# A change to a kernel

A Trainium2 kernel in raw Bass. Each change is traced through the code before it is run; then its result is given, and at the end why.

## The inputs

From the reference program:

~~~python
kernel_name = 'mk_xattn_ffn_d2_seqx_r8_188b6d'
~~~

The reference program's inputs, by name, type and shape:

~~~text
x: float32 [4, 256, 256]
itok_BxS_13_99985: int32 [4, 256]
ctx_2048: float32 [4, 256, 256]
L0_ffn_Wq: float32 [256, 256]
L0_ffn_Wk: float32 [256, 256]
L0_ffn_Wv: float32 [256, 256]
L0_ffn_Wo: float32 [256, 256]
L0_ffn_w_ln1: float32 [256]
L0_ffn_w_ln2: float32 [256]
L0_ffn_Wr: float32 [8, 256]
L0_ffn_Wg: float32 [8, 512, 256]
L0_ffn_Wu: float32 [8, 512, 256]
L0_ffn_Wd: float32 [8, 256, 512]
L1_xattn_w: float32 [256]
L1_xattn_u: float32 [256]
L1_ffn_w1: float32 [1024, 256]
L1_ffn_w2: float32 [256, 1024]
~~~

## The kernel

This version passes the check below. Parts that the changes do not touch are left out, as marked.

~~~python
import concourse.bass as bass
from concourse import mybir
from contextlib import ExitStack
def mixed_block_kernel(nc, x, ids, ctx_t, wqkv_t, wo_t, wr_t, wexp, ln1, ln2, decay, decay_row, bonus, w1_t, w2_t, out):
    F = mybir.dt.float32
    R = mybir.dt.float32r
    BF = mybir.dt.bfloat16
    I32 = mybir.dt.int32
    U32 = mybir.dt.uint32
    ALU = mybir.AluOpType
    ACT = mybir.ActivationFunctionType
    AX = mybir.AxisListType.X
    P = 128
    D = 256
    KC = D // P
    N = x.shape[0]
    NT = N // P
    B = 4
    S = N // B
    TB = S // P
    NE_A = ctx_t.shape[1]
    H = 16
# ... lines 23 to 31 left out
    EPS = 1e-5
    MAGIC = 12582912.0
    BIG = 1e30
    ctx = ExitStack()
    with ctx:
        base = ctx.enter_context(ExitStack())
        def sb(scope, name, shape, dt=F):
            return scope.enter_context(nc.sbuf_tensor(name, shape, dt))
        def sem(name):
            return ctx.enter_context(nc.semaphore(name))
        x_sb = sb(base, "x_sb", [P, NT, D])
# ... lines 43 to 50 left out
        ident = sb(base, "ident", [P, P])
        ident_b = sb(base, "ident_b", [P, P], BF)
        earlier = sb(base, "earlier", [P, P], BF)
# ... lines 54 to 106 left out
        wmean = sb(base, "wmean", [P, 2])
# ... lines 108 to 115 left out
        RING = 3
# ... lines 117 to 142 left out
        scope_b = ExitStack()
        q_pack1 = sb(scope_b, "q_pack1", [P, H // 2, S], R)
# ... lines 145 to 151 stand in the diff
        if CLEAR > 0:
            clear = sb(scope_b, "clear", [P, CLEAR])
        q_pack0 = sb(scope_b, "q_pack0", [P, H // 2, S], R)
        k_pack0 = sb(scope_b, "k_pack0", [P, H // 2, S], R)
# ... lines 156 to 158 left out
        o_t = sb(scope_e, "o_t", [P, H // 4, S])
# ... lines 160 to 164 left out
        scope_b.close()
# ... lines 166 to 177 left out
        scope_m.close()
        scope_w.close()
# ... lines 180 to 185 stand in the diff
        e_now = sb(scope_c, "e_now", [P, 2, KC, S])
# ... lines 187 to 200 stand in the diff
        qk_dram = nc.dram_tensor("qk_dram", (B, 2, 2, P, KC * S), F, kind="Internal").ap()
        xn_dram = nc.dram_tensor("xn_dram", (N, D), F, kind="Internal").ap()
# ... lines 203 to 208 left out
        in_expert = [sem(f"in_expert{i}") for i in range(RING)]
# ... lines 210 to 215 left out
        rstd_in = [sem(f"rstd_in{i}") for i in range(5)]
# ... lines 217 to 237 left out
        a_y01 = sem("a_y01")
        a_y_in = sem("a_y_in")
# ... lines 240 to 245 left out
        b_lo = sem("b_lo")
        parts_out = [sem(f"parts_out{b}") for b in range(B)]
        pack_in = [sem(f"pack_in{b}") for b in range(B)]
# ... lines 249 to 251 left out
        s_done = sem("s_done")
        max_done = sem("max_done")
        nm_tr = sem("nm_tr")
        nm_row = sem("nm_row")
        nm_in = [sem(f"nm_in{b}") for b in range(B)]
        st_done = sem("st_done")
# ... lines 258 to 264 left out
        ep_htc = sem("ep_htc")
# ... lines 266 to 303 left out
        c_ev = sem("c_ev")
        c_pq = sem("c_pq")
# ... lines 306 to 313 stand in the diff
        d_up = sem("d_up")
        d_gelu = sem("d_gelu")
        d_gr = sem("d_gr")
# ... lines 317 to 319 left out
        d_out = sem("d_out")
        out_done = [sem(f"out_done{i}") for i in range(2)]
        block = ctx.enter_context(nc.Block())
# ... lines 323 to 338 stand in the diff
            b, hp = m // HP, m % HP
            return b - 1 if b >= 1 and hp == at else None
        def quad_at(m):
            g = m // 2 - 1
# ... lines 343 to 349 stand in the diff
            return bank[KEY_BANK[b]][:, :].rearrange("p (k t) -> p k t", k=KC)
        @block.sync
        def _(sp):
            xv = x.rearrange("(i p) d -> p i d", p=P)
            sp.dma_start(x_sb[:, 0:2, :], xv[:, 0:2, :]).then_inc(in_x[0], 16)
            sp.dma_start(ctx_sb[:, :, :], ctx_t.rearrange("(k p) e f -> p k (e f)", p=P)).then_inc(in_ctx, 16)
            sp.dma_start(ids_sb[:, :], ids).then_inc(in_small, 16)
            sp.dma_start(x_sb[:, 2:NT, :], xv[:, 2:NT, :]).then_inc(in_x[1], 16)
            for dst, src in ((ln1_sb, ln1), (ln2_row, ln2.to_broadcast([P, D])), (decay_sb, decay), (w_row, decay_row), (bonus_sb, bonus)):
                sp.dma_start(dst[:, :], src).then_inc(in_small, 16)
            sp.dma_start(wqkv[:, :, :], wqkv_t.rearrange("(k p) n -> p k n", p=P)).then_inc(in_attn_w, 16)
            sp.dma_start(wo[:, :, :], wo_t.rearrange("(k p) n -> p k n", p=P)).then_inc(in_attn_w, 16)
            sp.dma_start(wr[:, :, :], wr_t.rearrange("(k p) n -> p k n", p=P)).then_inc(in_attn_w, 16)
            sp.dma_start(w1_raw.rearrange("p (k n) -> p k n", k=KC), w1_t.rearrange("k p n -> p k n")).then_inc(in_ffn_w, 16)
            sp.dma_start(w2_raw.rearrange("p (k n) -> p k n", k=FC), w2_t.rearrange("k p n -> p k n")).then_inc(in_ffn_w, 16)
            def load_expert(e):
                r = e % RING
                sp.dma_start(we_lo[:, r * WE:(r + 1) * WE].bitcast(F), wexp[e]).then_inc(in_expert[r], 16)
            for e in range(RING - 1):
                load_expert(e)
            def load_pack(b):
                sp.wait_ge(parts_out[b], 32)
                if b == 3:
                    sp.wait_ge(st_done, H)
                else:
                    sp.wait_ge(pack_ones, b + 1)
                for qk, pack, order in ((0, q_pack, (0, 1, 0)), (1, k_pack, (0, 0, 1))):
                    for odd in range(2):
                        for c, part in enumerate(order):
                            r0 = 64 * odd + HD * c
                            src = qk_dram[b, qk, part].rearrange("(o d c) (k n) -> o d (c k) n", o=2, d=HD, k=KC)[odd]
                            sp.dma_start(pack[b][r0:r0 + HD, :, :].bitcast(F), src).then_inc(pack_in[b], 16)
            def store_parts(b):
                for qk in range(2):
                    sp.wait_ge(b_lo, 2 * b + qk + 1)
                    sp.dma_start(qk_dram[b, qk].rearrange("l p (k n) -> p l k n", k=KC),
                                 qk_parts[:, qk, :, :, :].bitcast(F)).then_inc(parts_out[b], 16)
            def store_max(b):
                sp.wait_ge(nm_row, b + 1)
                for odd in range(2):
                    r0 = 64 * odd + 3 * HD
                    sp.dma_start(q_pack[b][r0:r0 + 1, :, :].bitcast(F), negmax_t[odd:H:2, :].bitcast(F)).then_inc(nm_in[b], 16)
            def store_x2(i):
                sp.wait_ge(ep_xn, i + 1)
                sp.dma_start(xn_dram[i * P:(i + 1) * P, :], x2_n[:, i % 2, :]).then_inc(xn_out[i % 2], 16)
# ... lines 395 to 402 left out
            store_max(1)
            load_pack(3)
# ... lines 405 to 415 stand in the diff
            for e in range(RING, NE):
                done = sp.value_load(incl_i[0:1, e - RING:e - RING + 1], min_val=0, max_val=NSLOT)
                sp.wait_ge(m_y, done + 1)
                load_expert(e)
            for i in range(NT):
                sp.wait_ge(d_out, i + 1)
                sp.dma_start(out[i * P:(i + 1) * P, :], x_out[:, i % 2, :]).then_inc(out_done[i % 2], 16)
            for u in range(2):
                sp.wait_ge(out_done[u], 16 * (NT // 2))
        @block.gpsimd
        def _(pool):
            g = nc.gpsimd
            chain = [0]
            def link(ins):
                chain[0] += 1
                ins.then_inc(pool_chain, 1)
                pool.wait_ge(pool_chain, chain[0])
            def rsqrt(kind, i):
                pool.wait_ge(stats_in[kind], i + 1)
                link(g.tensor_scalar(rs_tmp[:, kind, i, 0:1], mv[:, kind, i, 1:2], EPS, 1.0, ALU.add, ALU.mult))
                return g.tensor_tensor(rs[:, kind, i:i + 1], rs_tmp[:, kind, i, 0:1], neghalf[:, 0:1], ALU.pow)
# ... lines 437 to 440 left out
            for i in range(2):
                rsqrt(0, i).then_inc(rstd_in[0], 1)
# ... lines 443 to 449 left out
            for i in range(2, NT):
                rsqrt(0, i).then_inc(rstd_in[0], 1)
# ... lines 452 to 479 left out
            for i in range(NT):
                pool.wait_ge(a_y_in, i + 1)
                link(g.tensor_tensor(x_sb[:, i, :], x_sb[:, i, :], a_y[:, i % 2, 0, :], ALU.add))
                g.tensor_tensor(x_sb[:, i, :], x_sb[:, i, :], a_y[:, i % 2, 1, :], ALU.add).then_inc(a_x, 1)
# ... lines 484 to 486 left out
                g.tensor_tensor(rs_b[:, i, :], rs_tmp[:, 1, i, 0:2], neghalf[:, :], ALU.pow).then_inc(rstd_in[1], 1)
# ... lines 488 to 492 left out
            def split_expert(e):
                r = e % RING
                hi = we_hi[:, r * WE:(r + 1) * WE]
                lo = we_lo[:, r * WE:(r + 1) * WE]
                pool.wait_ge(in_expert[r], 16 * (e // RING + 1))
                link(g.tensor_scalar(hi, lo.bitcast(F), 1.0, 0.0, ALU.mult, ALU.add))
                g.tensor_tensor(lo, lo.bitcast(F), hi.bitcast(F), ALU.subtract).then_inc(split_done, 1)
            for m in range(NP + HP):
# ... lines 501 to 509 left out
                bt = ep_batch(m, EP_WO)
                if bt is not None:
                    tiles = slice(bt * TB, (bt + 1) * TB)
# ... lines 513 to 520 stand in the diff
            for s in range(NSLOT):
                if s >= GATHERS:
                    pool.wait_ge(xg_in[s % GATHERS], 16 * (s // GATHERS))
# ... lines 524 to 526 left out
            for e in range(RING, NE):
                split_expert(e)
            pool.wait_ge(stats_in[2], NT)
            for i in range(NT):
                g.tensor_tensor(x_sb[:, i, :], x_sb[:, i, :], res[:, i, :], ALU.add).then_inc(x12_in, 1)
# ... lines 532 to 541 left out
            def c_times_v(b):
                pool.wait_ge(c_e, b + 1)
                e = e_now[:, b % 2, :, :]
                link(g.tensor_scalar(e, e, E_MAX, 0.0, ALU.min, ALU.max))
# ... lines 546 to 561 stand in the diff
                rsqrt(3, i).then_inc(rstd_in[3], 1)
                if i + YB - 1 < NT:
                    gather(i + YB - 1)
                if i == 4:
                    c_times_v(0)
                if i == 5:
                    c_times_v(1)
            c_times_v(2)
# ... lines 570 to 584 stand in the diff
            act.wait_ge(in_ctx, 16)
            for k in range(KC):
                a.activation(ctx_hi[:, k, :], ctx_sb[:, k, :], ACT.Copy).then_inc(ctx_hi_in, 1)
            def a_first(i):
# ... lines 589 to 591 left out
                a.activation(a_hi[:, i % 2, :, :].rearrange("p k n -> p (k n)"), bank[4][:, 0:D],
                             ACT.Copy).then_inc(a_hi_in, 1)
            def a_share(i):
# ... lines 595 to 597 left out
                a.activation(a_u[:, i % 2, :], bank[0][:, 0:D], ACT.Copy, scale=emask[:, 0, i:i + 1]).then_inc(a_u0, 1)
            def a_shares2(i):
# ... lines 600 to 602 left out
                for e in range(2):
                    last = a.activation(a_y[:, i % 2, e, :], bank[2][:, e * D:(e + 1) * D], ACT.Copy,
                                        scale=emask[:, e, i:i + 1])
                last.then_inc(a_y01, 1)
            def b_turned(i):
                act.wait_ge(b_tr, i + 1)
                a.activation(h_t[:, :, i * P:(i + 1) * P], bank[6][:, 0:D].rearrange("p (k n) -> p k n", k=KC),
                             ACT.Copy).then_inc(b_ht, 1)
            def b_high(m):
# ... lines 612 to 615 left out
                a.activation(qk_parts[:, qk, 0, :, :], bank[7][:, :].rearrange("p (k n) -> p k n", k=KC),
                             ACT.Copy, scale=(HD ** -0.5 if qk == 0 else 1.0)).then_inc(b_hi, 1)
# ... lines 618 to 621 left out
            for i in range(NT):
# ... lines 623 to 629 left out
                a.activation(a_acthi[:, i % 2, :, :].rearrange("p k n -> p (k n)"), bank[5][:, 0:D],
                             ACT.Copy).then_inc(a_hi2_in, 1)
                if i + 1 < NT:
                    a_share(i + 1)
                if i + 2 < NT:
                    a_first(i + 2)
                a_shares2(i)
# ... lines 637 to 645 stand in the diff
                    act.wait_ge(av_done, H * (b - 1))
                if b < 2:
                    act.wait_ge(pack_ones, 5)
                a.activation(v_aug[:, b % 2, :, :, 0:HD],
                             bank[EP_X][:, :].rearrange("p (t h d) -> p t h d", t=TB, h=H), ACT.Copy).then_inc(b_vaug, 1)
            def nm_copy(b):
# ... lines 652 to 659 stand in the diff
                    for n in (2 * m, 2 * m + 1):
                        act.wait_ge(st_done, n + 1)
# ... lines 662 to 664 left out
                if m in NM_AT:
                    nm_copy(NM_AT[m])
                if m in P_AT:
                    b_high(P_AT[m])
                bt = ep_batch(m, EP_HT)
                if bt is not None:
                    act.wait_ge(ep_ht, bt + 1)
                    a.activation(ho_t[:, :, :, :].rearrange("p t k n -> p (t k n)"), bank[EP_Z][:, :], ACT.Copy)\
                        .then_inc(ep_htc, 1)
                bt = ep_batch(m, EP_XT)
# ... lines 675 to 683 left out
                if gidx is not None:
# ... lines 685 to 687 left out
                    a.activation(o_t[:, gidx % 4, :], bank[6][:, 0:S], ACT.Copy).then_inc(o_copied, 1)
            act.wait_ge(gate_d, 1)
            a.activation(gate[:, 1, :], gate[:, 0, :], ACT.Exp).then_inc(gate_e, 1)
            def m_xhigh(s):
# ... lines 692 to 694 left out
                a.activation(xg_hi[:, s % 2, :, :].rearrange("p k n -> p (k n)"), bank[0][:, 0:D],
                             ACT.Copy).then_inc(m_xhi, 1)
# ... lines 697 to 699 left out
            def m_ahigh(s):
                act.wait_ge(m_at, s + 1)
                a.activation(act_hi[:, s % 2, :, :].rearrange("p k n -> p (k n)"), bank[5][:, :],
                             ACT.Copy).then_inc(m_ahi, 1)
            def m_result(s):
# ... lines 705 to 707 left out
                a.activation(y_sb[:, s % 2, :], bank[6 + s % 2][:, 0:D], ACT.Copy).then_inc(m_yc, 1)
# ... lines 709 to 722 left out
            a.activation(p_st[:, :, :, 0:1], ctx_sb[:, :, :].rearrange("p k (b t) -> p b k t", b=B)[:, :, :, 0:1],
                         ACT.Copy, scale=Q_FIRST).then_inc(c_first, 1)
            a.activation(q_st[:, :, :, 0:1], ctx_sb[:, :, :].rearrange("p k (b t) -> p b k t", b=B)[:, :, :, 0:1],
                         ACT.Copy, scale=0.0, bias=Q_FIRST).then_inc(c_first, 1)
# ... lines 727 to 736 left out
            def c_divide(i):
# ... lines 738 to 742 left out
                a.activation(c_rec[:, i % 2, :], c_rec[:, i % 2, :], ACT.Exp, scale=-1.0).then_inc(c_guess, 1)
# ... lines 744 to 754 left out
            def d_h_copy(i):
                act.wait_ge(d_htr, i + 1)
                if i >= 2:
                    act.wait_ge(d_up, 2 * (i - 1))
# ... lines 759 to 765 stand in the diff
                    act.wait_ge(d_up, 2 * i + c + 1)
                    a.activation(q_g[:, i % 3, c * 512:(c + 1) * 512], bank[2 + c][:, :], ACT.Gelu,
                                 scale=q_deq[:, i, 0:1]).then_inc(d_gelu, 1)
            def d_g_copy(i):
                act.wait_ge(d_gtr, i + 1)
                if i >= 2:
                    act.wait_ge(d_down, i - 1)
                for c in range(2):
# ... lines 774 to 785 stand in the diff
            chain = [0]
            def link(ins):
                chain[0] += 1
                ins.then_inc(dve_chain, 1)
                dve.wait_ge(dve_chain, chain[0])
# ... lines 791 to 793 left out
            def normalise(dst, kind, i, src, factor=None):
                return v.tensor_scalar(dst, src, mv[:, kind, i, 0:1],
                                       rs[:, kind, i:i + 1] if factor is None else factor,
                                       ALU.subtract, ALU.mult)
            def a_norm(i):
                dve.wait_ge(rstd_in[0], i + 1)
                if i >= 2:
                    dve.wait_ge(a_tr, i - 1)
                normalise(a_h[:, i % 2, :], 0, i, x_sb[:, i, :]).then_inc(a_h_in, 1)
# ... lines 803 to 823 left out
            v.tensor_scalar(w_row[:, :], w_row[:, :], -1.0, 0.0, ALU.mult, ALU.min).then_inc(wkv_row, 1)
# ... lines 825 to 852 left out
            def a_others(i):
# ... lines 854 to 859 left out
                last.then_inc(a_y_in, 1)
            def b_stats(i):
                dve.wait_ge(a_x, i + 1)
                stats(1, i, x_sb[:, i, :])
            def b_norm(i):
                dve.wait_ge(rstd_in[1], i + 1)
# ... lines 866 to 868 left out
                normalise(xn_b[:, i % 2, :], 1, i, x_sb[:, i, :], rs_b[:, i, 1:2]).then_inc(b_xn, 1)
            def b_low(m):
                qk = m % 2
                dve.wait_ge(b_hi, m + 1)
                v.scalar_tensor_tensor(qk_parts[:, qk, 1, :, :], bank[7][:, :].rearrange("p (k n) -> p k n", k=KC),
                                       HD ** -0.5 if qk == 0 else 1.0, qk_parts[:, qk, 0, :, :].bitcast(F),
                                       ALU.mult, ALU.subtract).then_inc(b_lo, 1)
            def quantise(step):
                j = step // 3
                raw, dst = ((w1_raw, w1q), (w2_raw, w2q))[j]
                if step % 3 == 0:
                    link(v.tensor_scalar(raw, raw, wscale[:, j:j + 1], MAGIC, ALU.mult, ALU.add))
                elif step % 3 == 1:
                    link(v.tensor_scalar(raw, raw, MAGIC + 1.0, MAGIC - 1.0, ALU.min, ALU.max))
                else:
                    last = v.tensor_scalar(dst[:, :, :].rearrange("p k n -> p (k n)"), raw, MAGIC, None, ALU.subtract)
                    if j == 1:
                        last.then_inc(w_quant, 1)
            def row_max(m):
                b, h = where(m)
                dve.wait_ge(s_done, m + 1)
                if h == 0 and b >= 2:
                    dve.wait_ge(nm_tr, b - 1)
# ... lines 892 to 898 stand in the diff
            a_low(0)
            a_low(1)
            for i in range(2, 4):
                stats(0, i, x_sb[:, i, :])
            a_select(0)
            for i in range(4, NT):
                stats(0, i, x_sb[:, i, :])
            for i in range(NT):
# ... lines 907 to 922 left out
                if i == 1:
                    dve.wait_ge(in_ffn_w, 32)
                    v.tensor_reduce(wabs[:, 0:1], w1_raw, AX, ALU.add, apply_absolute_value=True)
                    v.tensor_reduce(wabs[:, 1:2], w2_raw, AX, ALU.add, apply_absolute_value=True).then_inc(w_abs_in, 1)
                if i == 2:
                    dve.wait_ge(w_tot, 1)
                    link(v.tensor_scalar(wmean[:, :], bank[7][:, 0:2], 1.0 / (F1 * D), EPS, ALU.mult, ALU.max))
                    v.reciprocal(wscale[:, :], wmean[:, :]).then_inc(w_scale_in, 1)
# ... lines 931 to 935 left out
            def row_pair(r):
                for n in (2 * r, 2 * r + 1):
                    row_max(n)
            a_others(7)
# ... lines 940 to 953 stand in the diff
                for t, src in enumerate((bank[EP_X], bank[EP_Y])):
                    o = src[:, :].rearrange("p (h c) -> p h c", h=H)
                    last = v.reciprocal(rden[:, t, :], o[:, :, HD])
                link(last)
                for t, src in enumerate((bank[EP_X], bank[EP_Y])):
                    o = src[:, :].rearrange("p (h c) -> p h c", h=H)
                    v.tensor_tensor(h_tok[:, t, :].rearrange("p (h d) -> p h d", h=H), o[:, :, 0:HD],
                                    rden[:, t, :].unsqueeze(2).to_broadcast([P, H, HD]), ALU.mult).then_inc(ep_h, 1)
            def ep_add(bt):
# ... lines 963 to 965 left out
                link(v.tensor_tensor(both, bank[EP_X][:, :], both, ALU.add))
# ... lines 967 to 972 left out
                for i in tiles:
                    v.scalar_tensor_tensor(rs_tmp[:, 2, i, 1:2], mv[:, 2, i, 0:1], mv[:, 2, i, 0:1], mv[:, 2, i, 1:2],
                                           ALU.mult, ALU.add).then_inc(stats_in[2], 1)
            def ep_rms(bt):
                dve.wait_ge(rstd_in[2], bt + 1)
                for i in range(bt * TB, (bt + 1) * TB):
                    if bt >= 1:
                        dve.wait_ge(xn_out[i % 2], 16 * bt)
                    v.scalar_tensor_tensor(x2_n[:, i % 2, :], res[:, i, :], rs[:, 2, i:i + 1], ln2_row[:, :],
                                           ALU.mult, ALU.mult).then_inc(ep_xn, 1)
# ... lines 983 to 1014 left out
            dve.wait_ge(ep_lgc, B)
# ... lines 1016 to 1023 left out
            v.tensor_tensor(picked[:, 0:NT, :], onehot[:, 0, :, :], onehot[:, 1, :, :], ALU.add).then_inc(picked_in, 1)
# ... lines 1025 to 1045 left out
            for c in range(2):
# ... lines 1047 to 1050 left out
                v.tensor_tensor(slot_val[:, c, :, :], slot_eq[:, c, :, :],
                                tok_no[:, :].unsqueeze(2).to_broadcast([P, NT, NSE]), ALU.mult).then_inc(route_oh, 1)
# ... lines 1053 to 1063 left out
            v.tensor_scalar(slot_r[:, :], ring_f[:, :], float(WE), None, ALU.mult).then_inc(route_pos, 1)
# ... lines 1065 to 1074 left out
            def m_gate(s):
                dve.wait_ge(m_sil, s + 1)
                dve.wait_ge(m_u, s + 1)
                v.tensor_tensor(act_m[:, s % 2, :], sil[:, s % 2, :], bank[3 + s % 2][:, :], ALU.mult).then_inc(m_act, 1)
# ... lines 1079 to 1096 left out
            def c_norm(i):
                dve.wait_ge(rstd_in[3], i + 1)
                if i >= 2:
                    dve.wait_ge(c_tr, i - 1)
                normalise(hc[:, i % 2, :], 3, i, x_sb[:, i, :]).then_inc(c_h, 1)
            def c_scans(b):
# ... lines 1103 to 1107 left out
                for k in range(KC):
                    last = v.tensor_tensor_scan(q_st[:, b, k, 1:S + 1], w_exp[:, k:k + 1].to_broadcast([P, S]),
                                                f[:, k, :], Q_FIRST, ALU.mult, ALU.add)
                link(v.tensor_tensor(fv, f, values_of(b), ALU.mult))
                for k in range(KC):
                    last = v.tensor_tensor_scan(p_st[:, b, k, 1:S + 1], w_exp[:, k:k + 1].to_broadcast([P, S]),
                                                fv[:, k, :], 0.0, ALU.mult, ALU.add)
                last.then_inc(c_pq, 1)
            def c_result(i):
                dve.wait_ge(c_guess, i + 1)
                r, low = c_rec[:, i % 2, :], c_low[:, i % 2, :]
                link(v.tensor_tensor(low, bank[i % 2][:, D:2 * D], r, ALU.mult))
                link(v.scalar_tensor_tensor(r, low, 2.0, r, ALU.subtract, ALU.mult))
                link(v.tensor_tensor(low, bank[i % 2][:, 0:D], r, ALU.mult))
# ... lines 1122 to 1150 stand in the diff
                c_norm(i - 1)
            c_scans(0)
# ... lines 1153 to 1162 left out
            for i in range(2, 4):
                c_result(i)
# ... lines 1165 to 1178 stand in the diff
            def mm3(dst, l_hi, l_lo, r_hi, r_lo, start, stop):
                t_.matmul(dst, l_hi, r_hi, start=start, stop=False)
                t_.matmul(dst, l_hi, r_lo, start=False, stop=False)
                return t_.matmul(dst, l_lo, r_hi, start=False, stop=stop)
            def transpose_d(dst, src, chunks=KC, idt=None):
                for k in range(chunks):
                    last = t_.transpose(dst[:, k * P:(k + 1) * P], src[:, k * P:(k + 1) * P],
                                        ident[:, :] if idt is None else idt)
                return last
# ... lines 1188 to 1212 left out
            def a_lower(i, c):
                pe.wait_ge(a_lo2_in, i + 1)
                if i >= 1:
                    pe.wait_ge(a_y01 if c == 0 else a_y_in, i)
                a_product(i, c, a_acthi, a_actlo, bank[2 + c][:, :]).then_inc(a_down, 1)
            def b_turn(i):
                pe.wait_ge(b_xn, i + 1)
                if i >= 1:
                    pe.wait_ge(b_ht, i)
                transpose_d(bank[6], xn_b[:, i % 2, :]).then_inc(b_tr, 1)
            def b_product(n):
# ... lines 1224 to 1227 left out
                else:
                    pe.wait_ge(b_lo, n)
# ... lines 1230 to 1240 left out
            for i in range(NT):
# ... lines 1242 to 1249 left out
                if i >= 2:
                    b_turn(i - 2)
                a_lower(i, 1)
                if i == 2:
                    pe.wait_ge(w_abs_in, 1)
                    pe.wait_ge(consts, 2)
                    t_.matmul(bank[7][:, 0:2], ones_f[:, :], wabs[:, :], start=True, stop=True).then_inc(w_tot, 1)
# ... lines 1257 to 1259 left out
            def v_proj(b):
                for t in range(TB):
                    for k in range(KC):
                        last = t_.matmul(bank[EP_X][:, t * D:(t + 1) * D], h_t[:, k, b * S + t * P:b * S + (t + 1) * P],
                                         wqkv[:, k, 2 * D:3 * D], start=(k == 0), stop=(k == KC - 1))
# ... lines 1265 to 1272 stand in the diff
                return b, j, [slice(64 * odd, 64 * odd + 3 * HD) for odd in range(2)]
            def score_row_pair(r):
# ... lines 1275 to 1288 stand in the diff
                            last.then_inc(s_done, 1)
            def score_col_pair(r):
# ... lines 1291 to 1296 left out
                parts = [slice(64 * odd, 64 * odd + 3 * HD + 1) for odd in range(2)]
                for odd in range(2):
                    t_.matmul(bank[4 + odd][:, 0:S], k[parts[odd], j, 0:P], q[parts[odd], j, :], start=True, stop=True)
                for odd in range(2):
                    t_.matmul(bank[4 + odd][:, S:S + P], k[parts[odd], j, P:S], q[parts[odd], j, P:S],
                              start=True, stop=True).then_inc(st_done, 1)
            def weighted_values(g):
                b = 4 * g // H
# ... lines 1305 to 1320 left out
            def ep_turn_o(bt):
                pe.wait_ge(o_copied, 4 * (bt + 1))
                pe.wait_ge(b_vaug, min(bt + 2, B))
# ... lines 1324 to 1330 left out
            def ep_turn_h(bt):
# ... lines 1332 to 1334 left out
                for t in range(TB):
                    last = transpose_d(bank[EP_Z][:, t * D:(t + 1) * D], h_tok[:, t, :])
                last.then_inc(ep_ht, 1)
            def ep_out(bt):
                pe.wait_ge(ep_htc, bt + 1)
                for t in range(TB):
                    for k in range(KC):
                        last = t_.matmul(bank[EP_X][:, t * D:(t + 1) * D], ho_t[:, t, k, :], wo[:, k, :],
                                         start=(k == 0), stop=(k == KC - 1))
                last.then_inc(ep_wo, 1)
            def ep_turn_x(bt):
                pe.wait_ge(ep_xn, TB * (bt + 1))
                for t in range(TB):
                    last = transpose_d(bank[EP_Y][:, t * D:(t + 1) * D], x2_n[:, t, :])
# ... lines 1349 to 1354 stand in the diff
                                         start=(k == 0), stop=(k == KC - 1))
                last.then_inc(ep_lg, 1)
# ... lines 1357 to 1372 stand in the diff
                    score_col_pair(m)
                if m in NM_AT:
                    max_rows(NM_AT[m])
                if m in P_AT:
                    b_product(P_AT[m])
                for at, piece in ((EP_OT, ep_turn_o), (EP_HT, ep_turn_h), (EP_WO, ep_out), (EP_XT, ep_turn_x),
                                  (EP_LG, ep_logits)):
                    bt = ep_batch(m, at)
# ... lines 1381 to 1387 stand in the diff
                    if b >= 1:
                        pe.wait_ge(stats_in[2], TB * b)
                    v_proj(b + 1)
                if m + LEAD < NP:
                    score_row_pair(m + LEAD)
# ... lines 1393 to 1397 left out
            t_.matmul(bank[1][:, 0:(NT + 1) * NE], earlier[:, :], flat, start=True, stop=False)
            for i in range(NT):
                reps = NT - i
                last = t_.matmul(bank[1][:, (i + 1) * NE:(NT + 1) * NE].rearrange("p (i e) -> p i e", i=reps),
# ... lines 1402 to 1480 left out
            def c_result(i):
# ... lines 1482 to 1487 left out
                cols = slice(tt * P, (tt + 1) * P)
                for j, (st, now) in enumerate(((q_st, e_now), (p_st, e_v))):
                    for k in range(KC):
                        dst = bank[i % 2][:, (1 - j) * D + k * P:(1 - j) * D + (k + 1) * P]
                        t_.matmul(dst, st[:, b, k, cols], ident[:, :], start=True, stop=False)
                        last = t_.matmul(dst, now[:, b % 2, k, cols], ident[:, :], start=False, stop=True)
                last.then_inc(c_ytr, 1)
            def d_h_turn(i):
# ... lines 1496 to 1502 stand in the diff
                    if i >= 1:
                        pe.wait_ge(d_gelu, 2 * (i - 1) + c + 1)
                    for k in range(KC):
                        last = t_.matmul(bank[2 + c][:, :], q_ht[:, i % 2, k, :], w1q[:, k, c * 512:(c + 1) * 512],
                                         start=(k == 0), stop=(k == KC - 1))
                    last.then_inc(d_up, 1)
            def d_g_turn(i):
                pe.wait_ge(d_gr, i + 1)
                if i >= 1:
                    pe.wait_ge(d_gtc, i)
                for c in range(2):
                    last = transpose_d(bank[4 + c], q_g[:, i % 3, c * 512:(c + 1) * 512], chunks=FC // 2)
                last.then_inc(d_gtr, 1)
            def d_down_products(i):
                pe.wait_ge(d_gtc, i + 1)
                if i >= 2:
                    pe.wait_ge(d_out, i - 1)
                elif i == 1:
                    pe.wait_ge(stats_in[4], NT - 1)
                for j in range(FC):
                    last = t_.matmul(bank[7 - i % 2 * 7][:, 0:D], q_gt[:, i % 2, j, :], w2q[:, j, :],
                                     start=(j == 0), stop=(j == FC - 1))
                last.then_inc(d_down, 1)
# ... lines 1526 to 1532 left out
                c_result(i)
            pe.wait_ge(w_quant, 1)
# ... lines 1535 to 1548 stand in the diff
    from concourse.bass_utils import run_bass_kernel_spmd
    def arr(name):
        return np.asarray(inputs[name])
    P, D = 128, 256
# ... lines 1553 to 1559 left out
    chunk, part = np.divmod(np.arange(D), P)
    odd_dim, jj = np.divmod(part, heads // 4)
    odd, dim = np.divmod(odd_dim, hd)
    spread = (2 * (jj * (D // P) + chunk) + odd) * hd + dim
# ... lines 1564 to 1591 left out
~~~

## The check

Each version is built for the chip and then run in the instruction-level simulator with its race detector on. The run must end, and the outputs must be finite and agree with the reference within bounds. A version can fail by a data race, a semaphore race, a deadlock, NaN or inf, wrong values, a read of memory that it has not written, or a refusal by the build. The simulator fills memory that was never written with NaN and refuses most reads of bytes that still belong to an earlier tile. The race detector takes semaphore waits and drains, with what follows from them, as order. Queue order serves between TensorE's matmuls and transposes, except in the row-tile case below; on another engine it does not order a compute instruction's write after an earlier compute instruction's read, whatever the distance. It also counts as data races, when nothing orders them, two engines on one PSUM bank and 32-partition quadrant, reads included; two matmuls from different row tiles of one tiling mode into one bank and quadrant; and two Pool instructions in which different Q7 cores both read or both write the same 16 partitions, the cores being counted from each operand's start partition. A wait on an engine's compute instruction covers its earlier compute instructions. Most reads of SBUF or PSUM bytes last written under another tensor's name are refused, padding included.

## Change 1, to the kernel above

~~~diff
--- before.py
+++ after.py
@@ -145,7 +145,7 @@
         k_pack1 = sb(scope_b, "k_pack1", [P, H // 2, S], R)
         E_sb = sb(scope_b, "E_sb", [P, E_RING, 3 * P])
         v_aug = sb(scope_b, "v_aug", [P, 2, TB, H, 2 * HD])
-        junk = sb(scope_b, "junk", [P, 2, 3 * P], BF)
+        junk = sb(scope_b, "junk", [P, 4, 3 * P], BF)
         negmax = sb(scope_b, "negmax", [P, 2, TB, H])
         negmax_t = sb(scope_b, "negmax_t", [H, S], R)
         rden = sb(scope_b, "rden", [P, 2, H])
@@ -180,6 +180,8 @@
         scope_c = ExitStack()
         E_MAX = 1e18
         Q_FIRST = 1e-15
+        H_AHEAD = 3
+        H_BUF = 3
         w_exp = sb(scope_c, "w_exp", [P, KC])
         p_st = sb(scope_c, "p_st", [P, B, KC, S + 1])
         q_st = sb(scope_c, "q_st", [P, B, KC, S + 1])
@@ -187,14 +189,14 @@
         e_v = sb(scope_c, "e_v", [P, 2, KC, S])
         c_rec = sb(scope_c, "c_rec", [P, 2, D])
         c_low = sb(scope_c, "c_low", [P, 2, D])
-        q_h = sb(scope_c, "q_h", [P, 2, D])
+        q_h = sb(scope_c, "q_h", [P, H_BUF, D])
         q_ht = sb(scope_c, "q_ht", [P, 2, KC, P], BF)
         q_g = sb(scope_c, "q_g", [P, 3, F1])
         q_gt = sb(scope_c, "q_gt", [P, 2, FC, P], BF)
-        q_top = sb(scope_c, "q_top", [P, NT + 2, 2])
-        q_unit = sb(scope_c, "q_unit", [P, NT + 2, 2])
-        q_inv = sb(scope_c, "q_inv", [P, NT + 2, 2])
-        q_deq = sb(scope_c, "q_deq", [P, NT + 2, 2])
+        q_top = sb(scope_c, "q_top", [P, NT, 2])
+        q_unit = sb(scope_c, "q_unit", [P, NT, 2])
+        q_inv = sb(scope_c, "q_inv", [P, NT, 2])
+        q_deq = sb(scope_c, "q_deq", [P, NT, 2])
         x_out = sb(scope_c, "x_out", [P, 2, D])
         scope_c.close()
         bank = [ctx.enter_context(nc.psum_tensor(f"bank{i}", [P, 512], F)) for i in range(8)]
@@ -306,8 +308,9 @@
         c_ytr = sem("c_ytr")
         c_ln = sem("c_ln")
         c_guess = sem("c_guess")
-        d_inv = sem("d_inv")
-        d_deq = sem("d_deq")
+        d_inv_h = sem("d_inv_h")
+        d_inv_g = sem("d_inv_g")
+        d_deq_h = sem("d_deq_h")
         d_hr = sem("d_hr")
         d_htr = sem("d_htr")
         d_htc = sem("d_htc")
@@ -323,16 +326,18 @@
         NP = B * H // 2
         HP = H // 2
         LEAD = 12
-        NM_AT = {(b + 1) * HP - LEAD: b for b in range(1, B)}
+        NM_AT = {(b + 1) * HP - LEAD + 1: b for b in range(1, B)}
         P_AT = {1: 6, 3: 7}
         QUANT_AT = 2
         W_PIECES = 4
-        SPLIT_AT = [2 * HP, 3 * HP]
-        EP_OT, EP_HT, EP_WO, EP_RMS, EP_XT, EP_LG = 1, 2, 3, 4, 5, 6
+        SPLIT_AT = [2 * HP + 2, 2 * HP + 6, 3 * HP + 2]
+        EP_OT, EP_HT, EP_WO, EP_RMS, EP_XT, EP_LG = 1, 2, 3, 4, 6, 7
         V_AT = 4
         EP_X, EP_Y, EP_Z = 0, 1, 7
-        def row_banks(b):
-            return bank[0:2] if b == 0 else bank[2:4]
+        def row_banks(r):
+            return bank[0:2] if r < LEAD and r % 2 == 0 else bank[2:4]
+        def row_bank_free(r):
+            return 2 * (r - 1) if r < LEAD else 2 * r
         def where(n):
             return n // H, n % H
         def ep_batch(m, at):
@@ -343,7 +348,6 @@
             return g if m % 2 == 0 and 0 <= g < NP // 2 else None
         KEY_BANK = [4, 5, 7, 3]
         EXP_BANK = [6, 2, 6, 2]
-        G_LAG = 2
         def values_of(b):
             return ctx_sb[:, :, b * S:(b + 1) * S]
         def keys_of(b):
@@ -405,11 +409,11 @@
             store_max(2)
             for i in range(TB):
                 store_x2(i)
+            sp.wait_ge(st_done, 2 * H)
+            load_expert(RING - 1)
             store_max(3)
             for i in range(TB, 2 * TB):
                 store_x2(i)
-            sp.wait_ge(st_done, 3 * H)
-            load_expert(RING - 1)
             for i in range(2 * TB, NT):
                 store_x2(i)
             sp.wait_ge(route_pos, 1)
@@ -513,8 +517,6 @@
                     pool.wait_ge(stats_in[2], TB * (bt + 1))
                     link(g.tensor_scalar(rs_tmp[:, 2, tiles, 1], rs_tmp[:, 2, tiles, 1], EPS, 1.0, ALU.add, ALU.mult))
                     g.tensor_tensor(rs[:, 2, tiles], rs_tmp[:, 2, tiles, 1], neghalf[:, :], ALU.pow).then_inc(rstd_in[2], 1)
-            pool.wait_ge(st_done, B * H)
-            split_expert(RING - 1)
             pool.wait_ge(route_tok, 1)
             for u in range(2):
                 pool.wait_ge(xn_out[u], 16 * (NT // 2))
@@ -546,16 +548,14 @@
                 if b >= 2:
                     pool.wait_ge(c_ytr, TB * (b - 1))
                 g.tensor_tensor(e_v[:, b % 2, :, :], e, values_of(b), ALU.mult).then_inc(c_ev, 1)
-            def d_round(step):
-                if step < NT:
-                    pool.wait_ge(d_inv, step + 1)
-                    g.tensor_scalar(q_h[:, step % 2, :], q_h[:, step % 2, :], q_inv[:, step, 0:1], MAGIC,
-                                    ALU.mult, ALU.add).then_inc(d_hr, 1)
-                i = step - G_LAG
-                if i >= 0:
-                    pool.wait_ge(d_inv, step + 1)
-                    g.tensor_scalar(q_g[:, i % 3, :], q_g[:, i % 3, :], q_inv[:, step, 1:2], MAGIC,
-                                    ALU.mult, ALU.add).then_inc(d_gr, 1)
+            def d_round_h(i):
+                pool.wait_ge(d_inv_h, i + 1)
+                h = q_h[:, i % H_BUF, :]
+                g.tensor_scalar(h, h, q_inv[:, i, 0:1], MAGIC, ALU.mult, ALU.add).then_inc(d_hr, 1)
+            def d_round_g(i):
+                pool.wait_ge(d_inv_g, i + 1)
+                g.tensor_scalar(q_g[:, i % 3, :], q_g[:, i % 3, :], q_inv[:, i, 1:2], MAGIC,
+                                ALU.mult, ALU.add).then_inc(d_gr, 1)
             for i in range(YB - 1):
                 gather(i)
             for i in range(NT):
@@ -570,15 +570,15 @@
             for i in range(2):
                 rsqrt(4, i).then_inc(rstd_in[4], 1)
             c_times_v(3)
-            for i in range(2, 4):
+            for i in range(2, 5):
                 rsqrt(4, i).then_inc(rstd_in[4], 1)
-            for step in range(NT + G_LAG):
-                d_round(step)
-                if step < 2:
-                    rsqrt(4, step + 4).then_inc(rstd_in[4], 1)
-                if step == 1:
-                    for i in range(6, 8):
-                        rsqrt(4, i).then_inc(rstd_in[4], 1)
+            for i in range(H_AHEAD):
+                d_round_h(i)
+                rsqrt(4, i + 5).then_inc(rstd_in[4], 1)
+            for i in range(NT):
+                d_round_g(i)
+                if i + H_AHEAD < NT:
+                    d_round_h(i + H_AHEAD)
         @block.scalar
         def _(act):
             a = nc.scalar
@@ -637,9 +637,7 @@
                 if i >= 2:
                     b_turned(i - 2)
             b_high(4)
-            b_turned(6)
             b_high(5)
-            b_turned(7)
             def v_copy(b):
                 act.wait_ge(b_v, b + 1)
                 if b >= 2:
@@ -652,8 +650,10 @@
                 act.wait_ge(nm_tr, b + 1)
                 if b >= 1:
                     act.wait_ge(nm_in[b - 1], 32)
-                a.activation(negmax_t[:, :], row_banks(b)[0][0:H, 0:S], ACT.Copy, scale=-1.0).then_inc(nm_row, 1)
+                a.activation(negmax_t[:, :], bank[EP_Z][0:H, 0:S], ACT.Copy, scale=-1.0).then_inc(nm_row, 1)
             nm_copy(0)
+            b_turned(6)
+            b_turned(7)
             for m in range(NP + HP):
                 b, hp = m // HP, m % HP
                 if m < NP:
@@ -759,7 +759,7 @@
                 a.activation(q_ht[:, i % 2, :, :].rearrange("p k n -> p (k n)"), bank[6][:, 0:D],
                              ACT.Copy, bias=-MAGIC).then_inc(d_htc, 1)
             def d_gelu_of(i):
-                act.wait_ge(d_deq, i + 1)
+                act.wait_ge(d_deq_h, i + 1)
                 if i >= 3:
                     act.wait_ge(d_gtr, i - 2)
                 for c in range(2):
@@ -774,12 +774,14 @@
                     last = a.activation(q_gt[:, i % 2, 4 * c:4 * c + 4, :].rearrange("p k n -> p (k n)"),
                                         bank[4 + c][:, :], ACT.Copy, bias=-MAGIC)
                 last.then_inc(d_gtc, 1)
-            for step in range(NT + G_LAG):
+            d_h_copy(0)
+            for step in range(NT + 2):
                 if step < NT:
-                    d_h_copy(step)
                     d_gelu_of(step)
-                if step >= G_LAG:
-                    d_g_copy(step - G_LAG)
+                if step + 1 < NT:
+                    d_h_copy(step + 1)
+                if step >= 2:
+                    d_g_copy(step - 2)
         @block.vector
         def _(dve):
             v = nc.vector
@@ -892,7 +894,7 @@
                 for t in range(TB):
                     keys = (t + 1) * P
                     last = v.tensor_tensor_reduce(
-                        out=junk[:, m % 2, t * P:t * P + keys], in0=row_banks(b)[h % 2][:, t * P:t * P + keys],
+                        out=junk[:, m % 4, t * P:t * P + keys], in0=row_banks(m // 2)[h % 2][:, t * P:t * P + keys],
                         in1=causal[:, 2 * P - keys:2 * P], scale=1.0, scalar=-3e38, op0=ALU.add, op1=ALU.max,
                         accum_out=negmax[:, b % 2, t, h:h + 1])
                 last.then_inc(max_done, 1)
@@ -940,14 +942,17 @@
             dve.wait_ge(consts, 2)
             row_pair(0)
             b_low(4)
+            row_pair(1)
+            b_stats(7)
+            for r in range(2, 6):
+                row_pair(r)
+            b_low(5)
+            for r in range(6, 8):
+                row_pair(r)
             b_norm(6)
-            b_stats(7)
-            row_pair(1)
-            row_pair(2)
-            b_low(5)
-            row_pair(3)
+            row_pair(8)
             b_norm(7)
-            for r in range(4, LEAD):
+            for r in range(9, LEAD):
                 row_pair(r)
             def ep_norm(bt):
                 dve.wait_ge(ep_ot, bt + 1)
@@ -1122,29 +1127,28 @@
                 link(v.tensor_tensor(x_sb[:, i, :], x_sb[:, i, :], low, ALU.subtract))
                 link(v.bn_stats(stat6[:, i % 2, :], x_sb[:, i, :]))
                 v.bn_aggr(mv[:, 4, i, :], stat6[:, i % 2, :]).then_inc(stats_in[4], 1)
-            def d_scales(step):
-                has_h, i = step < NT, step - G_LAG
-                if has_h:
-                    dve.wait_ge(rstd_in[4], step + 1)
-                    if step >= 2:
-                        dve.wait_ge(d_htr, step - 1)
-                    h = q_h[:, step % 2, :]
-                    link(normalise(h, 4, step, x_sb[:, step, :]))
-                    last = v.tensor_reduce(q_top[:, step, 0:1], h, AX, ALU.max, apply_absolute_value=True)
-                if i >= 0:
-                    dve.wait_ge(d_gelu, 2 * (i + 1))
-                    last = v.tensor_reduce(q_top[:, step, 1:2], q_g[:, i % 3, :], AX, ALU.max, apply_absolute_value=True)
-                link(last)
-                part = slice(0 if has_h else 1, 2 if i >= 0 else 1)
-                link(v.tensor_scalar(q_unit[:, step, part], q_top[:, step, part], EPS, 1.0 / 127.0, ALU.max, ALU.mult))
-                v.reciprocal(q_inv[:, step, part], q_unit[:, step, part]).then_inc(d_inv, 1)
-                v.tensor_tensor(q_deq[:, step, part], q_unit[:, step, part], wmean[:, part], ALU.mult).then_inc(d_deq, 1)
+            def d_h_scales(i):
+                dve.wait_ge(rstd_in[4], i + 1)
+                if i >= H_BUF:
+                    dve.wait_ge(d_htr, i - H_BUF + 1)
+                h = q_h[:, i % H_BUF, :]
+                link(normalise(h, 4, i, x_sb[:, i, :]))
+                link(v.tensor_reduce(q_top[:, i, 0:1], h, AX, ALU.max, apply_absolute_value=True))
+                link(v.tensor_scalar(q_unit[:, i, 0:1], q_top[:, i, 0:1], EPS, 1.0 / 127.0, ALU.max, ALU.mult))
+                v.reciprocal(q_inv[:, i, 0:1], q_unit[:, i, 0:1]).then_inc(d_inv_h, 1)
+                v.tensor_tensor(q_deq[:, i, 0:1], q_unit[:, i, 0:1], wmean[:, 0:1], ALU.mult).then_inc(d_deq_h, 1)
+            def d_g_scales(i):
+                dve.wait_ge(d_gelu, 2 * (i + 1))
+                link(v.tensor_reduce(q_top[:, i, 1:2], q_g[:, i % 3, :], AX, ALU.max, apply_absolute_value=True))
+                link(v.tensor_scalar(q_unit[:, i, 1:2], q_top[:, i, 1:2], EPS, 1.0 / 127.0, ALU.max, ALU.mult))
+                v.tensor_tensor(q_deq[:, i, 1:2], q_unit[:, i, 1:2], wmean[:, 1:2], ALU.mult)
+                v.reciprocal(q_inv[:, i, 1:2], q_unit[:, i, 1:2]).then_inc(d_inv_g, 1)
             def d_last(i):
                 dve.wait_ge(d_down, i + 1)
                 if i >= 2:
                     dve.wait_ge(out_done[i % 2], 16 * (i // 2))
                 v.scalar_tensor_tensor(x_out[:, i % 2, :], bank[7 - i % 2 * 7][:, 0:D],
-                                       q_deq[:, i + G_LAG, 1:2], x_sb[:, i, :], ALU.mult, ALU.add).then_inc(d_out, 1)
+                                       q_deq[:, i, 1:2], x_sb[:, i, :], ALU.mult, ALU.add).then_inc(d_out, 1)
             c_combine(0)
             for i in range(1, 5):
                 c_combine(i)
@@ -1165,14 +1169,15 @@
             c_scans(3)
             for i in range(4, NT):
                 c_result(i)
-                if i < 6:
-                    d_scales(i - 4)
-            for step in range(2, NT + G_LAG):
-                d_scales(step)
-                if step >= 5:
-                    d_last(step - 5)
-            for i in range(5, NT):
-                d_last(i)
+                if i < 4 + H_AHEAD:
+                    d_h_scales(i - 4)
+            for i in range(NT + 2):
+                if i < NT:
+                    d_g_scales(i)
+                if i + H_AHEAD < NT:
+                    d_h_scales(i + H_AHEAD)
+                if i >= 2:
+                    d_last(i - 2)
         @block.tensor
         def _(pe):
             t_ = nc.tensor
@@ -1265,8 +1270,14 @@
                 last.then_inc(b_v, 1)
             def max_rows(b):
                 pe.wait_ge(max_done, H * (b + 1))
+                if b == 0:
+                    pe.wait_ge(b_lo, 6)
+                elif b == 1:
+                    pe.wait_ge(b_lo, 2 * B)
+                else:
+                    pe.wait_ge(ep_htc, b - 1)
                 for t in range(TB):
-                    last = t_.transpose(row_banks(b)[0][0:H, t * P:(t + 1) * P], negmax[:, b % 2, t, :], ident[:, :])
+                    last = t_.transpose(bank[EP_Z][0:H, t * P:(t + 1) * P], negmax[:, b % 2, t, :], ident[:, :])
                 last.then_inc(nm_tr, 1)
             def heads_of(r):
                 b, j = r // HP, r % HP
@@ -1275,14 +1286,14 @@
                 b, j, parts = heads_of(r)
                 if j == 0:
                     pe.wait_ge(pack_in[b], 192)
-                    if b >= 2:
-                        pe.wait_ge(nm_row, b)
-                if r >= 1:
-                    pe.wait_ge(max_done, 2 * r)
+                if r == 1:
+                    pe.wait_ge(a_y_in, NT)
+                elif r >= 2:
+                    pe.wait_ge(max_done, row_bank_free(r))
                 q, k = q_pack[b], k_pack[b]
                 for t in range(TB):
                     for odd in range(2):
-                        last = t_.matmul(row_banks(b)[odd][:, t * P:t * P + (t + 1) * P],
+                        last = t_.matmul(row_banks(r)[odd][:, t * P:t * P + (t + 1) * P],
                                          q[parts[odd], j, t * P:(t + 1) * P], k[parts[odd], j, 0:(t + 1) * P],
                                          start=True, stop=True)
                         if t == TB - 1:
@@ -1349,6 +1360,7 @@
                 last.then_inc(ep_xt, 1)
             def ep_logits(bt):
                 pe.wait_ge(ep_xtc, bt + 1)
+                pe.wait_ge(nm_row, min(bt + 3, B))
                 for t in range(TB):
                     for k in range(KC):
                         last = t_.matmul(bank[EP_Z][:, t * NE:(t + 1) * NE], x2_t[:, t, k, :], wr[:, k, :],
@@ -1357,16 +1369,14 @@
             score_row_pair(0)
             score_row_pair(1)
             b_product(5)
-            score_row_pair(2)
-            b_turn(6)
-            score_row_pair(3)
-            score_row_pair(4)
-            b_turn(7)
-            for r in range(5, HP):
+            for r in range(2, 9):
                 score_row_pair(r)
             max_rows(0)
-            for r in range(HP, LEAD):
-                score_row_pair(r)
+            score_row_pair(9)
+            b_turn(6)
+            score_row_pair(10)
+            b_turn(7)
+            score_row_pair(11)
             for m in range(NP + HP):
                 b, hp = m // HP, m % HP
                 if m < NP:
@@ -1381,7 +1391,7 @@
                     if bt is not None:
                         piece(bt)
                 if m == 0:
-                    pe.wait_ge(nm_row, 1)
+                    pe.wait_ge(max_done, 2 * (LEAD - 1))
                     v_proj(0)
                 if hp == V_AT and b + 1 < B:
                     pe.wait_ge(b_vaug, b + 1)
@@ -1496,7 +1506,7 @@
                 pe.wait_ge(d_hr, i + 1)
                 if i >= 1:
                     pe.wait_ge(d_htc, i)
-                transpose_d(bank[6], q_h[:, i % 2, :]).then_inc(d_htr, 1)
+                transpose_d(bank[6], q_h[:, i % H_BUF, :]).then_inc(d_htr, 1)
             def d_up_products(i):
                 pe.wait_ge(d_htc, i + 1)
                 for c in range(2):
@@ -1535,14 +1545,17 @@
             pe.wait_ge(c_pq, B)
             for i in range(6, NT):
                 c_result(i)
-            for step in range(NT + G_LAG + 1):
-                if step < NT:
-                    d_h_turn(step)
-                    d_up_products(step)
-                if step >= G_LAG + 1:
-                    d_down_products(step - G_LAG - 1)
-                if G_LAG <= step < NT + G_LAG:
-                    d_g_turn(step - G_LAG)
+            d_h_turn(0)
+            d_up_products(0)
+            for step in range(NT + 3):
+                if 2 <= step < NT + 2:
+                    d_g_turn(step - 2)
+                if step + 1 < NT:
+                    d_h_turn(step + 1)
+                if step >= 3:
+                    d_down_products(step - 3)
+                if step + 1 < NT:
+                    d_up_products(step + 1)
 def kernel(**inputs):
     import numpy as np
     import concourse.bacc as bacc
~~~

### Trace

1. Hunks in order.
 - `junk`: 2 to 4 slots, +1536 bytes per partition.
 - `H_AHEAD`, `H_BUF` = 3; `q_h` 3 slots (+1024 bytes), `q_top`..`q_deq` 10 to 8 rows.
 - `d_inv`/`d_deq` become `d_inv_h`, `d_inv_g`, `d_deq_h`.
 - `NM_AT` one step later, `SPLIT_AT` three entries, `EP_XT`/`EP_LG` 6/7, `row_banks(r)`, `row_bank_free`.
 - SP: `load_expert(RING - 1)` now after `st_done` 2H, before `store_max(3)`.
 - Pool: the `st_done, B * H` wait and last split are removed; rounding is separated into h and g.
 - ACT: `b_turned(6)`, `(7)` after `nm_copy(0)`; `nm_copy` reads bank 7; new step order.
 - DVE: `junk` index, prologue order, scale functions.
 - PE: `max_rows` in bank 7, score waits, `ep_logits` wait, `v_proj(0)` wait, last loop.

2. Row score banks. For r<12, even r uses banks 0 and 1, odd r banks 2 and 3; then always 2 and 3. `row_bank_free(2)` = 2, the finish of pair 0; r=11 gives 20, the finish of pair 9; r=12 gives 24, pair 11. Each is the previous user of that bank. r=1 opens banks 2 and 3 under `pe.wait_ge(a_y_in, NT)`. Does that cover ACT's reads of bank 2 in `a_shares2(7)`? Pool reads both `a_y` slots, which ACT writes, on `a_y_in` alone, so `a_y_in` must follow `a_y01`; the `a_others` body itself is left out. DVE reads with `row_banks(m // 2)[h % 2]`, the same pair index.

3. `junk`. Pair r's DVE writes wait on `s_done`, whose matmuls waited only for pair r-2. Two slots would be reused by unordered pairs. With `m % 4`, head 4 meets head 0 and pair 2 waited for `max_done` 2. From r=12 the wait is stricter. The new slots fit the new slack.

4. Prologue deadlock check.
 - PE: scores 0, 1, `b_product(5)` (needs `b_lo` 5, after `row_pair(0)`), scores 2 to 8, `max_rows(0)` (`max_done` 16, `b_lo` 6), score 9, `b_turn(6)`, score 10, `b_turn(7)`, score 11.
 - DVE: `b_low(5)` after pair 5; pairs 6, 7; `b_norm(6)`; pair 8; `b_norm(7)`.
 - Score 7 needs `max_done` 12, already there; score 8 needs 14.
 - ACT finishes `b_high(5)`, then `nm_copy(0)` on `nm_tr` 1, then `b_turned(6)`, which lets `b_turn(7)` pass `b_ht` 7.
 - Score 8 now precedes `max_rows(0)` and needs `pack_in[1]`. SP's order of `load_pack(1)` and `store_max(0)` is in lines left out. Nothing printed closes a cycle.

5. Bank 7, the new place for the maxima. `max_rows(0)` waits `b_lo` 6, so both readers of product 5 are done. The next writer is `b_product(6)` at m=1. Its printed wait is `b_lo`, and the `nm_row` wait at m=0 is gone, so does ACT's read still stand unprotected? `score_col_pair(0)` reads the stored maxima row of `q_pack`, which comes after `nm_row` through `nm_in[0]`; its wait lines are left out, but that read needs the order already. PE therefore passes m=0 only after `nm_copy(0)`.

6. Later bank 7 uses. `max_rows(1)` at m=5 waits `b_lo` 8; products 6 and 7 are at m=1 and 3. `ep_turn_h(0)` at m=10 follows the columns of batch 1, behind `nm_in[1]`. `max_rows(2)` at m=13 waits `ep_htc` 1. `ep_logits(0)` at m=15 waits `nm_row` 3. `max_rows(3)` at m=21 waits `ep_htc` 2, and `ep_logits(1)` at m=23 waits `nm_row` 4. The PSUM page counts any two engines on one bank and quadrant as a collision; each pair here has a semaphore.

7. `v_proj(0)` writes bank 0 with `max_done` 22. The last even pair below 12 is r=10, finished at 22, and maxima no longer live in bank 0. This closes.

8. Late `b_turned(7)`: it reads bank 6 and writes `h_t` tile 7. `weighted_values(0)` writes bank 6 only with exponentials that ACT issues later, so a wait on those covers it. `b_product(6)` needs tiles 6 and 7; earlier products need the same kind of `b_ht` wait, though lines 1224 to 1227 are left out.

9. `EP_XT` 6, `EP_LG` 7: both are below HP=8, and batch 3 ends at m=39 < 40. Bank 1 is written at m=14; `ep_logits(0)` waits `ep_xtc` 1 at m=15, before `ep_turn_o(1)` at m=17. `x2_n` is rewritten by `ep_rms(1)` after work that depends on PE's m=19.

10. Expert slot 2. The load now follows `st_done` 32, not 48. `load_pack(3)` waits `st_done` H, so pack 3 appears to reuse pack 0, leaving pack 1 dead after 2H. This suits slot 2 overlaying batch 1's pack, but the layout lines are left out. DVE's loop uses `SPLIT_AT` in lines left out; three entries match the removed third split. `in_expert[2]` reaches 16 without needing Pool: SP's prior waits are `ep_xn` 2 and `st_done` 32. `store_max(3)` then comes before column 24. Whether `we_hi` slot 2 is free at m=26 cannot be settled here.

11. Last phase, h side. DVE issues `d_h_scales(0..2)` after `c_result(4..6)`. Pool's `rsqrt(4, 4)` needs five results, present before `d_inv_h` 1; `rsqrt(4, 5)` to 7 follow `c_result(5..7)`. `d_h_scales(3)` rewrites slot 0 after `d_htr` 1, the transpose of tile 0. `d_h_scales(7)` waits `d_htr` 5, tile 4, same slot 1.

12. First trips.
 - PE does turn and up 0, 1, 2, then `d_g_turn(0)`: gelu 0 gives `d_gelu` 2, DVE `d_inv_g` 1, Pool `d_gr` 1.
 - `d_h_turn(3)` needs `d_hr` 4, which Pool gives after `d_round_g(0)`, from `d_inv_h` 4. No loop.
 - `d_up_products(3)` needs `d_htc` 4, from ACT step 2 after gelu 2, before `d_g_copy(0)`.

13. Middle and end. PE step 5: `d_g_turn(3)` needs `d_gtc` 3, ACT's step 4, which needs `d_down` 1 from PE step 3. `d_down_products(2)` waits `d_out` 1, given in DVE trip 2. `d_gelu_of(4)` waits `d_gtr` 2, so `q_g` slot 1 is free. Trip 9 runs `d_last(7)`; PE step 10 issues `d_down_products(7)` after `d_out` 6, trip 7. All counts are reached.

14. Scale bytes. `d_g_scales` writes `q_deq` without a semaphore, then `q_inv` with `d_inv_g`. `d_last` waits `d_down`, whose chain passes through `d_inv_g`, and a later DVE completion covers the earlier write. The VectorE page's stale scalar warning is thus met. ACT's scale waits `d_deq_h`. Columns 0 and 1 are written separately before use.

15. Weighing. Every printed bank, slot and count change has its matching wait. The riskiest new access is the maxima in bank 7 among projections and logits, closed by the `b_lo`, `ep_htc` and `nm_row` waits. The remaining doubt is the unseen overlay of expert slot 2 and of the shifted tensors. The forecast is a pass.

Verdict before the run: it passes the check (chance of passing: 72 in 100).

### Result

The version passed the check. It also gave the right result on a Trainium2 chip.

## Why change 1 passed

A near version failed with a data race:

~~~text
PsumBankConflict: PSUM bank conflict (core 0): DVE READ(bank3) and the earlier PE WRITE(bank3) both use PSUM bank 3, partitions 0-31, and nothing orders them: the earlier instruction is PE instruction #265 and engine DVE is only synchronized with PE instructions through #253.
Prior Instruction I-3393 :  PE Matmult out=[dt.float32@bank3_set+128:[[512, 128], [1, 256]]] in=[dt.float32r@k_pack0_set+131328:[[2048, 48], [1, 256]], dt.float32r@q_pack0_set+131456:[[2048, 48], [1, 128]]] start_tensor_calc=True stop_tensor_calc=True tile_size=(64, 128) tile_position=(64, 0)  update:S[s_done]++1
[cut]
~~~

From that version to this one:

~~~diff
--- before.py
+++ after.py
@@ -146,5 +146,5 @@
         E_sb = sb(scope_b, "E_sb", [P, E_RING, 3 * P])
         v_aug = sb(scope_b, "v_aug", [P, 2, TB, H, 2 * HD])
-        junk = sb(scope_b, "junk", [P, 2, 3 * P], BF)
+        junk = sb(scope_b, "junk", [P, 4, 3 * P], BF)
         negmax = sb(scope_b, "negmax", [P, 2, TB, H])
         negmax_t = sb(scope_b, "negmax_t", [H, S], R)
@@ -895,5 +895,5 @@
                     keys = (t + 1) * P
                     last = v.tensor_tensor_reduce(
-                        out=junk[:, m % 2, t * P:t * P + keys], in0=row_banks(m // 2)[h % 2][:, t * P:t * P + keys],
+                        out=junk[:, m % 4, t * P:t * P + keys], in0=row_banks(m // 2)[h % 2][:, t * P:t * P + keys],
                         in1=causal[:, 2 * P - keys:2 * P], scale=1.0, scalar=-3e38, op0=ALU.add, op1=ALU.max,
                         accum_out=negmax[:, b % 2, t, h:h + 1])
@@ -1287,5 +1287,7 @@
                 if j == 0:
                     pe.wait_ge(pack_in[b], 192)
-                if row_bank_free(r) > 0:
+                if r == 1:
+                    pe.wait_ge(a_y_in, NT)
+                elif r >= 2:
                     pe.wait_ge(max_done, row_bank_free(r))
                 q, k = q_pack[b], k_pack[b]
@@ -1390,5 +1392,5 @@
                         piece(bt)
                 if m == 0:
-                    pe.wait_ge(nm_row, 1)
+                    pe.wait_ge(max_done, 2 * (LEAD - 1))
                     v_proj(0)
                 if hp == V_AT and b + 1 < B:
~~~

The easiest place to break is the second row-score pair. The new `row_banks(r)` sends r=1 to `bank[2:4]`, while `row_bank_free(1)` is 2 * (1 - 1) = 0, so no `max_done` count holds it back. Bank 3 still belongs to the earlier phase: `a_lower(i, 1)` fills it, and its next use waits for `a_y_in`. `pe.wait_ge(a_y_in, NT)` supplies that wait for r=1.

The near version had only `if row_bank_free(r) > 0:`, false for r=1. Its message names the unordered PE write: a matmul from `k_pack0` and `q_pack0` into bank3 at element 128. The q offset 131456 is 64 × 2048 + 256 + 128, so j=1, t=1, odd=1: the closing matmul of pair 1, which updates `s_done`. The DVE read is likely in `a_others(7)`, just ahead of the row pairs; its body is left out. DVE was synchronised with PE only through #253, and the write was #265.

The deciding rule is in the skill page on PSUM and in the message alike: two engines on one bank and quadrant need an order, reads included. Before the change, `row_banks(b)` kept batch 0 in `bank[0:2]`, and every r >= 1 waited for `max_done` 2r, so bank 3 was reached only after DVE's row maxima, queued behind `a_others(7)`.

The trace in hindsight. The forecast was right. Step 2 decided it: it quoted `pe.wait_ge(a_y_in, NT)`, though it asked only about ACT's reads of bank 2 and not the DVE read of bank 3 that failed in the near version.

Step 10 is false in "without needing Pool: SP's prior waits are ep_xn 2 and st_done 32". `ep_xn` 2 comes from `ep_rms(0)`, which waits for `rstd_in[2]` 1 from Pool, given at m=11; `store_max(2)` also waits for `nm_row` 3. Pool's m=11 and DVE's `ep_rms(0)` at m=12, which waits for it, precede DVE's split entry 26, so no loop follows.

Steps 2, 4, 5, 8 and 10 leaned on left-out lines. For the simulator, the pass settles the expert-slot overlay and the late `b_turned(7)`.

To carry over. When a change gives a PSUM bank to an earlier user, evaluate the new wait count at the first trips: where it yields zero, look for a wait on the previous phase's last reader of that bank, on whichever engine it ran.
